# Griffin recurrent block, gated MLP and ReLU MLP with normalisations

A Trainium2 kernel in raw Bass, and a series of changes to it. Each change is traced through the code, then its result is given.

The kernel cuts the tokens into eight chunks of 512 and processes two chunks per loop trip, every second chunk continuing the recurrence of the one before it. Each compute engine runs its own program: a prologue for the first chunk's recurrent part, then periods in which the MLPs of chunk `c` are interleaved with the recurrent part of `after(c)`. Every matmul operand is split into a high and a low FP32R part, and three products are summed in PSUM; hidden units pass through the four-slot `ring` on their way to `units_hi` and `units_lo`. Semaphores alone order the engines and the DMAs, and `at(chunk, per_chunk, n)` turns a step of a chunk into a running count.

## The inputs

The reference program's inputs, by name, type and shape:

~~~text
L0_attn_x: float32 [4, 1024, 256]
L0_attn_norm1_w: float32 [256]
L0_attn_Wx: float32 [256, 256]
L0_attn_Wy: float32 [256, 256]
L0_attn_conv_w: float32 [4, 256]
L0_attn_conv_b: float32 [256]
L0_attn_Wi: float32 [256, 256]
L0_attn_Wa: float32 [256, 256]
L0_attn_lam: float32 [256]
L0_attn_Wo: float32 [256, 256]
L0_attn_norm2_w: float32 [256]
L0_attn_Wg: float32 [256, 1024]
L0_attn_Wu: float32 [256, 1024]
L0_attn_Wd: float32 [1024, 256]
L0_ffn_W1: float32 [256, 1024]
L0_ffn_b1: float32 [1024]
L0_ffn_W2: float32 [1024, 256]
L0_ffn_b2: float32 [256]
~~~

## The kernel

This version passes the check below.

~~~python
from contextlib import ExitStack
import concourse.bass as bass
from concourse import mybir
FP32 = mybir.dt.float32
FP32R = mybir.dt.float32r
ACT = mybir.ActivationFunctionType
ALU = mybir.AluOpType
P = 128
T = 512
TT = T // P
TAPS = 4
LOOKBACK = TAPS - 1
RMS_EPS = 1e-6
LN_EPS = 1e-5
C_CONST = 8.0
GATE_FLOOR = 1e-12
RING = 4
DMA = 16
def at(chunk, per_chunk, n):
    pair, k = chunk
    return pair * (2 * per_chunk) + (k * per_chunk + n)
def before(chunk):
    pair, k = chunk
    return pair, k - 1
def after(chunk):
    pair, k = chunk
    return pair, k + 1
def griffin_mlp_kernel(nc, x, norm1_w, Wx, Wy, conv_w, conv_b, Wi, Wa, lam, Wo, norm2_w, Wg, Wu, Wd,
                       W1, b1, W2, b2, out):
    B, S, D = x.shape
    H = Wg.shape[1]
    KD = D // P
    KH = H // P
    PAIRS = TT // 2
    CHUNKS = B * S // T
    assert S == 2 * T and KD == 2 and 2 * D == T and KH == 2 * RING
    x_dram = x.rearrange("b s d -> (b s) d").rearrange("(c t p) d -> c p t d", t=TT, p=P)
    out_dram = out.rearrange("b s d -> (b s) d").rearrange("(c t p) d -> c p t d", t=2, p=P)
    ctx = ExitStack()
    with ctx:
        def sb(name, shape, dt=FP32):
            return ctx.enter_context(nc.sbuf_tensor(name, shape, dt))
        def sem(name):
            return ctx.enter_context(nc.semaphore(name))
        dram = {"x": Wx, "y": Wy, "a": Wa, "i": Wi, "o": Wo, "g": Wg, "u": Wu, "d": Wd, "1": W1, "2": W2}
        w_hi, w_lo = {}, {}
        for n, w in dram.items():
            w_hi[n] = sb(f"w_{n}_hi", [P, w.shape[0] // P, w.shape[1]], FP32R)
            w_lo[n] = sb(f"w_{n}_lo", [P, w.shape[0] // P, w.shape[1]], FP32R)
        VECS = {"n1": 0, "cb": 2, "lam": 4, "n2": 6, "cw": 8, "b1": 16}
        NV = 16 + KH
        vec_rows = sb("vec_rows", [NV, P])
        vecs = sb("vecs", [P, NV])
        ident = sb("ident", [P, P])
        b2_rows = sb("b2_rows", [P, D])
        minus_half = sb("minus_half", [P, TT])
        half_c = sb("half_c", [P, KD])
        sp = sb("sp", [P, 5, KD])
        xs = [sb(f"xs{i}", [P, TT, D]) for i in range(2)]
        normed = sb("normed", [P, TT, D])
        h1 = sb("h1", [P, TT, D])
        row = sb("row", [P, TT, D])
        ss1 = sb("ss1", [P, TT])
        ss2 = sb("ss2", [P, TT])
        rstd1 = sb("rstd1", [P, TT])
        rstd2 = sb("rstd2", [P, TT])
        ln_stats = sb("ln_stats", [P, TT, 6])
        ln_mv = sb("ln_mv", [P, TT, 2])
        ln_rstd = sb("ln_rstd", [P, TT])
        tT_hi = sb("tT_hi", [P, KD, T], FP32R)
        tT_lo = sb("tT_lo", [P, KD, T], FP32R)
        mT_hi = sb("mT_hi", [P, KD, T], FP32R)
        mT_lo = sb("mT_lo", [P, KD, T], FP32R)
        uT_hi = sb("uT_hi", [P, KD, T], FP32R)
        uT_lo = sb("uT_lo", [P, KD, T], FP32R)
        xv = sb("xv", [P, KD, LOOKBACK + T])
        xb = sb("xb", [P, KD, T])
        decay = sb("decay", [P, KD, T])
        inp = sb("inp", [P, KD, T])
        gy = sb("gy", [P, KD, T])
        xtail = sb("xtail", [P, KD, LOOKBACK])
        h_last = sb("h_last", [P, KD])
        ring = sb("ring", [P, RING, T])
        psum = [ctx.enter_context(nc.psum_tensor(f"psum{i}", [P, T], FP32)) for i in range(8)]
        def vec(name, m):
            return vecs[:, VECS[name] + m:VECS[name] + m + 1]
        vecs_loaded = sem("vecs_loaded")
        b2_loaded = sem("b2_loaded")
        w_loaded = {n: sem(f"w_{n}_loaded") for n in dram}
        hi_split = {n: sem(f"w_{n}_hi_split") for n in dram}
        lo_split = {n: sem(f"w_{n}_lo_split") for n in dram}
        ident_zero = sem("ident_zero")
        ident_ready = sem("ident_ready")
        consts_ready = sem("consts_ready")
        vecs_transposed = sem("vecs_transposed")
        vecs_ready = sem("vecs_ready")
        lam_step = sem("lam_step")
        lam_abs = sem("lam_abs")
        lam_exp = sem("lam_exp")
        x_loaded = [sem(f"x_loaded{i}") for i in range(2)]
        out_stored = sem("out_stored")
        x_squared = sem("x_squared")
        rms1_ms = sem("rms1_ms")
        rms1_rstd = sem("rms1_rstd")
        t_ready = sem("t_ready")
        tT_done = sem("tT_done")
        tT_hi_ready = sem("tT_hi_ready")
        tT_lo_ready = sem("tT_lo_ready")
        wx_done = sem("wx_done")
        xhead_ready = sem("xhead_ready")
        xraw_ready = sem("xraw_ready")
        xtail_saved = sem("xtail_saved")
        tap_done = sem("tap_done")
        taps_added = sem("taps_added")
        xb_hi_ready = sem("xb_hi_ready")
        xb_lo_ready = sem("xb_lo_ready")
        wa_done = sem("wa_done")
        wi_done = sem("wi_done")
        wy_done = sem("wy_done")
        tanh_a_ready = sem("tanh_a_ready")
        tanh_i_ready = sem("tanh_i_ready")
        a_ready = sem("a_ready")
        a_squared = sem("a_squared")
        gate_room = sem("gate_room")
        gate_ready = sem("gate_ready")
        ix_ready = sem("ix_ready")
        b_ready = sem("b_ready")
        h_ready = sem("h_ready")
        h_saved = sem("h_saved")
        gy_ready = sem("gy_ready")
        hy_ready = sem("hy_ready")
        hy_hi_ready = sem("hy_hi_ready")
        hy_lo_ready = sem("hy_lo_ready")
        wo_done = sem("wo_done")
        h1_ready = sem("h1_ready")
        h1_squared = sem("h1_squared")
        rms2_ms = sem("rms2_ms")
        rms2_rstd = sem("rms2_rstd")
        u_ready = sem("u_ready")
        xh_ready = sem("xh_ready")
        uT_done = sem("uT_done")
        uT_hi_ready = sem("uT_hi_ready")
        uT_lo_ready = sem("uT_lo_ready")
        gate_done = sem("gate_done")
        up_done = sem("up_done")
        gelu_ready = sem("gelu_ready")
        gu_ready = sem("gu_ready")
        gu_hi_ready = sem("gu_hi_ready")
        gu_lo_ready = sem("gu_lo_ready")
        wd_done = sem("wd_done")
        s1_ready = sem("s1_ready")
        x1_ready = sem("x1_ready")
        x1T_done = sem("x1T_done")
        x1T_hi_ready = sem("x1T_hi_ready")
        x1T_lo_ready = sem("x1T_lo_ready")
        b2_added = sem("b2_added")
        w1_done = sem("w1_done")
        relu_ready = sem("relu_ready")
        hid_hi_ready = sem("hid_hi_ready")
        hid_lo_ready = sem("hid_lo_ready")
        w2_done = sem("w2_done")
        s2_ready = sem("s2_ready")
        out_ready = sem("out_ready")
        pool_carried = sem("pool_carried")
        dve_carried = sem("dve_carried")
        bn_done = [sem(f"bn{i}_done") for i in (1, 2)]
        mv_done = [sem(f"mv{i}_done") for i in (1, 2)]
        ve_done = [sem(f"ve{i}_done") for i in (1, 2)]
        ln_rstd_ready = [sem(f"ln{i}_rstd_ready") for i in (1, 2)]
        with nc.sbuf_tensor("raw_weights", [P, 4, KD * H], FP32) as raw:
            pass
        units_hi = sb("units_hi", [P, KH, T], FP32R)
        units_lo = sb("units_lo", [P, KH, T], FP32R)
        DD = KD * D
        raw_of = {
            "x": raw[:, 0, 0:DD], "y": raw[:, 0, DD:2 * DD], "a": raw[:, 0, 2 * DD:3 * DD],
            "i": raw[:, 0, 3 * DD:4 * DD], "o": row[:, 0:2, :].rearrange("p t d -> p (t d)"),
            "g": raw[:, 1, :], "u": raw[:, 2, :], "d": raw[:, 3, :], "1": raw[:, 0, :], "2": raw[:, 1, :],
        }
        def raw_w(n, k):
            width = dram[n].shape[1]
            return raw_of[n][:, k * width:(k + 1) * width]
        block = ctx.enter_context(nc.Block())
        @block.sync
        def _(sync):
            def load_x(chunk):
                pair, k = chunk
                sync.dma_start(xs[k % 2][:, :, :],
                               x_dram[bass.ds(pair * 2 + k, 1), :, :, :].rearrange("c p t d -> (c p) t d")
                               ).then_inc(x_loaded[k % 2], DMA)
            def load_w(n):
                kt = dram[n].shape[0] // P
                sync.dma_start(raw_of[n].rearrange("p (k n) -> p k n", k=kt),
                               dram[n].rearrange("(k p) n -> p k n", p=P)).then_inc(w_loaded[n], DMA)
            def store_out(chunk):
                pair, k = chunk
                for q in range(PAIRS):
                    sync.wait_ge(out_ready, at(chunk, 4, 2 * q + 2))
                    sync.dma_start(out_dram[bass.ds(pair * (2 * PAIRS) + (k * PAIRS + q), 1), :, :, :]
                                   .rearrange("c p t d -> (c p) t d"),
                                   row[:, 2 * q:2 * q + 2, :]).then_inc(out_stored, DMA)
            sync.sem_inc(out_stored, DMA)
            load_x((0, 0))
            for src, name, rows in ((norm1_w, "n1", KD), (conv_b, "cb", KD), (lam, "lam", KD),
                                    (norm2_w, "n2", KD), (b1, "b1", KH)):
                sync.dma_start(vec_rows[VECS[name]:VECS[name] + rows, :],
                              src.rearrange("(k p) -> k p", p=P)).then_inc(vecs_loaded, DMA)
            sync.dma_start(vec_rows[VECS["cw"]:VECS["cw"] + TAPS * KD, :],
                          conv_w.rearrange("t (k p) -> (t k) p", p=P)).then_inc(vecs_loaded, DMA)
            for n in ("x", "y", "a", "i", "g", "u", "o", "d"):
                load_w(n)
            load_x((0, 1))
            sync.dma_start(b2_rows[:, :], b2.partition_broadcast(P)).then_inc(b2_loaded, DMA)
            for n in ("x", "y", "a", "i"):
                sync.wait_ge(hi_split[n], KD)
                sync.wait_ge(lo_split[n], KD)
            load_w("1")
            sync.wait_ge(hi_split["g"], KD)
            sync.wait_ge(lo_split["g"], KD)
            load_w("2")
            def period(chunk, more):
                if more:
                    sync.wait_ge(s1_ready, at(chunk, 2, 2))
                    load_x(after(after(chunk)))
                store_out(chunk)
            with sync.Fori(0, CHUNKS // 2 - 1) as pair:
                period((pair, 0), True)
                period((pair, 1), True)
            period((CHUNKS // 2 - 1, 0), False)
            period((CHUNKS // 2 - 1, 1), False)
            sync.wait_ge(out_stored, DMA + CHUNKS * PAIRS * DMA)
        @block.tensor
        def _(pe):
            def product(dst, n, m, hi, lo):
                for k in range(KD):
                    cols = slice(m * P, (m + 1) * P)
                    nc.tensor.matmul(dst, w_hi[n][:, k, cols], hi[:, k, :], start=(k == 0), stop=False)
                    nc.tensor.matmul(dst, w_hi[n][:, k, cols], lo[:, k, :], start=False, stop=False)
                    last = nc.tensor.matmul(dst, w_lo[n][:, k, cols], hi[:, k, :],
                                            start=False, stop=(k == KD - 1))
                return last
            def product_by_tokens(dst, n, tt, hi, lo):
                tiles = dram[n].shape[0] // P
                for k in range(tiles):
                    toks = slice(tt * P, (tt + 1) * P)
                    nc.tensor.matmul(dst, hi[:, k, toks], w_hi[n][:, k, :], start=(k == 0), stop=False)
                    nc.tensor.matmul(dst, hi[:, k, toks], w_lo[n][:, k, :], start=False, stop=False)
                    last = nc.tensor.matmul(dst, lo[:, k, toks], w_hi[n][:, k, :],
                                            start=False, stop=(k == tiles - 1))
                return last
            def transposed(src, done):
                for f in range(KD):
                    for tt in range(TT):
                        last = nc.tensor.transpose(psum[4 + f][:, tt * P:(tt + 1) * P],
                                                   src[:, tt, f * P:(f + 1) * P], ident[:, :])
                    last.then_inc(done, 1)
            def half_bank(bank, tt):
                return psum[bank + tt // 2][:, (tt % 2) * D:(tt % 2 + 1) * D]
            def transpose_t(c):
                pe.wait_ge(uT_lo_ready, at(before(c), 2, 2))
                pe.wait_ge(t_ready, at(c, 4, 4))
                transposed(normed, tT_done)
            def mix_x(c):
                pe.wait_ge(tT_lo_ready, at(c, 2, 2))
                for m in range(KD):
                    product(psum[6 + m][:, :], "x", m, tT_hi, tT_lo).then_inc(wx_done, 1)
            def mix_gates(c):
                pe.wait_ge(xb_lo_ready, at(c, 2, 2))
                for m in range(KD):
                    product(psum[6 + m][:, :], "a", m, mT_hi, mT_lo).then_inc(wa_done, 1)
                for m in range(KD):
                    product(psum[m][:, :], "i", m, mT_hi, mT_lo).then_inc(wi_done, 1)
            def mix_y(c):
                for m in range(KD):
                    pe.wait_ge(tanh_a_ready, at(c, 2, m + 1))
                    product(psum[6 + m][:, :], "y", m, tT_hi, tT_lo).then_inc(wy_done, 1)
            def mix_out(c):
                pe.wait_ge(hy_lo_ready, at(c, 2, 2))
                for tt in range(TT):
                    last = product_by_tokens(half_bank(4, tt), "o", tt, uT_hi, uT_lo)
                    if tt % 2:
                        last.then_inc(wo_done, 1)
            def transpose_u(c):
                pe.wait_ge(u_ready, at(c, 4, 4))
                transposed(normed, uT_done)
            def gate_up(c, m):
                if m == 0:
                    pe.wait_ge(uT_lo_ready, at(c, 2, 2))
                if m >= 2:
                    pe.wait_ge(gu_ready, at(c, 8, m - 1))
                bank = 2 * (m % 2)
                product(psum[bank][:, :], "g", m, uT_hi, uT_lo).then_inc(gate_done, 1)
                product(psum[bank + 1][:, :], "u", m, uT_hi, uT_lo).then_inc(up_done, 1)
            def down(c):
                pe.wait_ge(gu_lo_ready, at(c, 8, 8))
                for tt in range(TT):
                    last = product_by_tokens(half_bank(4, tt), "d", tt, units_hi, units_lo)
                    if tt % 2:
                        last.then_inc(wd_done, 1)
            def transpose_x1(c):
                pe.wait_ge(x1_ready, at(c, 4, 4))
                transposed(row, x1T_done)
            def mlp_up(c, mixing):
                for m in range(KH):
                    if m == 0:
                        pe.wait_ge(x1T_lo_ready, at(c, 2, 2))
                    if m == 2 and mixing:
                        pe.wait_ge(tanh_i_ready, at(after(c), 2, 2))
                    if m >= RING:
                        pe.wait_ge(relu_ready, at(c, 8, m - RING + 1))
                    product(psum[(m + 2) % RING][:, :], "1", m, mT_hi, mT_lo).then_inc(w1_done, 1)
            def mlp_down(c, tiles):
                if tiles[0] == 0:
                    pe.wait_ge(hid_lo_ready, at(c, 8, 8))
                for tt in tiles:
                    last = product_by_tokens(half_bank(6, tt), "2", tt, units_hi, units_lo)
                    if tt % 2:
                        last.then_inc(w2_done, 1)
            def period(c, mixing):
                for m in range(KH - 1):
                    gate_up(c, m)
                if mixing:
                    transpose_t(after(c))
                gate_up(c, KH - 1)
                if mixing:
                    mix_x(after(c))
                down(c)
                if mixing:
                    mix_gates(after(c))
                transpose_x1(c)
                if mixing:
                    mix_y(after(c))
                mlp_up(c, mixing)
                if mixing:
                    mix_out(after(c))
                mlp_down(c, range(TT - 1))
                if mixing:
                    transpose_u(after(c))
                mlp_down(c, range(TT - 1, TT))
            pe.wait_ge(ident_ready, 1)
            pe.wait_ge(vecs_loaded, 6 * DMA)
            nc.tensor.transpose(psum[0][:, 0:NV], vec_rows[:, :], ident[0:NV, 0:NV]).then_inc(vecs_transposed, 1)
            first = (0, 0)
            transpose_t(first)
            pe.wait_ge(lo_split["x"], KD)
            pe.wait_ge(hi_split["x"], KD)
            mix_x(first)
            pe.wait_ge(lo_split["y"], KD)
            pe.wait_ge(hi_split["y"], KD)
            for m in range(KD):
                product(psum[2 + m][:, :], "y", m, tT_hi, tT_lo).then_inc(wy_done, 1)
            for n in ("a", "i"):
                pe.wait_ge(lo_split[n], KD)
                pe.wait_ge(hi_split[n], KD)
            pe.wait_ge(vecs_ready, 1)
            mix_gates(first)
            pe.wait_ge(lo_split["o"], KD)
            pe.wait_ge(hi_split["o"], KD)
            mix_out(first)
            transpose_u(first)
            for n in ("g", "u", "d", "1", "2"):
                pe.wait_ge(lo_split[n], dram[n].shape[0] // P)
                pe.wait_ge(hi_split[n], dram[n].shape[0] // P)
            with pe.Fori(0, CHUNKS // 2 - 1) as pair:
                period((pair, 0), True)
                period((pair, 1), True)
            period((CHUNKS // 2 - 1, 0), True)
            period((CHUNKS // 2 - 1, 1), False)
        @block.scalar
        def _(act):
            def square_x(c):
                pair, k = c
                act.wait_ge(x_loaded[k % 2], pair * DMA + (k // 2 + 1) * DMA)
                for tt in range(TT):
                    last = nc.scalar.activation(normed[:, tt, :], xs[k % 2][:, tt, :], ACT.Square,
                                                accum_out=ss1[:, tt:tt + 1])
                last.then_inc(x_squared, 1)
            def split_hi(dst, bank, done, ready, c):
                for f in range(KD):
                    act.wait_ge(done, at(c, 2, f + 1))
                    nc.scalar.activation(dst[:, f, :], psum[bank + f][:, :], ACT.Copy).then_inc(ready, 1)
            def conv_start(c):
                for m in range(KD):
                    act.wait_ge(wx_done, at(c, 2, m + 1))
                    if m == 0:
                        act.wait_ge(hy_ready, at(before(c), 2, 2))
                    nc.scalar.activation(xv[:, m, LOOKBACK:LOOKBACK + T], psum[6 + m][:, :],
                                         ACT.Copy).then_inc(xraw_ready, 1)
                    nc.scalar.activation(xb[:, m, :], psum[6 + m][:, :], ACT.Identity, bias=vec("cb", m),
                                         scale=vec("cw", LOOKBACK * KD + m)).then_inc(tap_done, 1)
            def xb_hi(c):
                for m in range(KD):
                    act.wait_ge(taps_added, at(c, 6, 4 + m + 1))
                    nc.scalar.activation(mT_hi[:, m, :], xb[:, m, :], ACT.Copy).then_inc(xb_hi_ready, 1)
            def decay_gate(c):
                for m in range(KD):
                    act.wait_ge(wa_done, at(c, 2, m + 1))
                    nc.scalar.activation(decay[:, m, :], psum[6 + m][:, :], ACT.Tanh,
                                         scale=0.5).then_inc(tanh_a_ready, 1)
                for m in range(KD):
                    act.wait_ge(tanh_a_ready, at(c, 2, m + 1))
                    nc.scalar.activation(decay[:, m, :], decay[:, m, :], ACT.Exp, bias=half_c[:, m:m + 1],
                                         scale=half_c[:, m:m + 1]).then_inc(a_ready, 1)
            def square_decay(c):
                act.wait_ge(xtail_saved, at(c, 1, 1))
                for m in range(KD):
                    act.wait_ge(a_ready, at(c, 2, m + 1))
                    nc.scalar.activation(xv[:, m, 0:T], decay[:, m, :], ACT.Square).then_inc(a_squared, 1)
            def input_gate(c):
                for m in range(KD):
                    act.wait_ge(wi_done, at(c, 2, m + 1))
                    nc.scalar.activation(inp[:, m, :], psum[m][:, :], ACT.Tanh,
                                         scale=0.5).then_inc(tanh_i_ready, 1)
            def gate_scale(c):
                for m in range(KD):
                    act.wait_ge(gate_room, at(c, 2, m + 1))
                    nc.scalar.activation(xv[:, m, 0:T], xv[:, m, 0:T], ACT.Sqrt,
                                         scale=-0.25).then_inc(gate_ready, 1)
            def gelu_y(c, bank=6):
                for m in range(KD):
                    act.wait_ge(wy_done, at(c, 2, m + 1))
                    nc.scalar.activation(gy[:, m, :], psum[bank + m][:, :],
                                         ACT.Gelu_apprx_tanh).then_inc(gy_ready, 1)
            def square_h1(c):
                for tt in range(TT):
                    act.wait_ge(h1_ready, at(c, 2, tt // 2 + 1))
                    last = nc.scalar.activation(normed[:, tt, :], h1[:, tt, :], ACT.Square,
                                                accum_out=ss2[:, tt:tt + 1])
                last.then_inc(h1_squared, 1)
            def gelu_gate(c, m):
                act.wait_ge(gate_done, at(c, 8, m + 1))
                if m >= RING:
                    act.wait_ge(gu_lo_ready, at(c, 8, m - RING + 1))
                nc.scalar.activation(ring[:, m % RING, :], psum[2 * (m % 2)][:, :],
                                     ACT.Gelu_apprx_tanh).then_inc(gelu_ready, 1)
            def relu(c, m):
                act.wait_ge(w1_done, at(c, 8, m + 1))
                if m >= RING:
                    act.wait_ge(hid_lo_ready, at(c, 8, m - RING + 1))
                nc.scalar.activation(ring[:, m % RING, :], psum[(m + 2) % RING][:, :], ACT.Relu,
                                     bias=vec("b1", m)).then_inc(relu_ready, 1)
            def period(c, mixing):
                for m in range(KH - 1):
                    gelu_gate(c, m)
                    if m == 1 and mixing:
                        square_x(after(c))
                if mixing:
                    split_hi(tT_hi, 4, tT_done, tT_hi_ready, after(c))
                gelu_gate(c, KH - 1)
                if mixing:
                    conv_start(after(c))
                    xb_hi(after(c))
                    decay_gate(after(c))
                split_hi(mT_hi, 4, x1T_done, x1T_hi_ready, c)
                if mixing:
                    square_decay(after(c))
                    input_gate(after(c))
                    gate_scale(after(c))
                relu(c, 0)
                if mixing:
                    gelu_y(after(c))
                for m in range(1, KH):
                    relu(c, m)
                if mixing:
                    square_h1(after(c))
                    split_hi(uT_hi, 4, uT_done, uT_hi_ready, after(c))
            first = (0, 0)
            square_x(first)
            act.wait_ge(vecs_ready, 1)
            nc.scalar.activation(sp[:, 0, :], vecs[:, VECS["lam"]:VECS["lam"] + KD], ACT.Abs).then_inc(lam_abs, 1)
            act.wait_ge(lam_abs, 1)
            nc.scalar.activation(sp[:, 1, :], sp[:, 0, :], ACT.Exp, scale=-1.0).then_inc(lam_exp, 1)
            split_hi(tT_hi, 4, tT_done, tT_hi_ready, first)
            for n in ("x", "y", "a", "i"):
                act.wait_ge(w_loaded[n], DMA)
                for k in range(KD):
                    if n in "xy":
                        act.wait_ge(vecs_ready, 1)
                        ins = nc.scalar.activation(w_hi[n][:, k, :], raw_w(n, k), ACT.Copy, scale=vec("n1", k))
                    else:
                        ins = nc.scalar.activation(w_hi[n][:, k, :], raw_w(n, k), ACT.Copy)
                    ins.then_inc(hi_split[n], 1)
            conv_start(first)
            gelu_y(first, bank=2)
            xb_hi(first)
            act.wait_ge(consts_ready, 1)
            decay_gate(first)
            square_decay(first)
            input_gate(first)
            gate_scale(first)
            act.preload_act_table(ACT.Gelu_apprx_tanh)
            square_h1(first)
            split_hi(uT_hi, 4, uT_done, uT_hi_ready, first)
            with act.Fori(0, CHUNKS // 2 - 1) as pair:
                period((pair, 0), True)
                period((pair, 1), True)
            period((CHUNKS // 2 - 1, 0), True)
            period((CHUNKS // 2 - 1, 1), False)
        @block.vector
        def _(dve):
            def split_lo(dst, hi, hi_ready, ready, c):
                for f in range(KD):
                    dve.wait_ge(hi_ready, at(c, 2, f + 1))
                    nc.vector.tensor_tensor(dst[:, f, :], psum[4 + f][:, :], hi[:, f, :].bitcast(FP32),
                                            ALU.subtract).then_inc(ready, 1)
            def convolve(c):
                dve.wait_ge(xhead_ready, at(c, 1, 1))
                for step, tap in enumerate(reversed(range(LOOKBACK))):
                    for m in range(KD):
                        if step == 0:
                            dve.wait_ge(xraw_ready, at(c, 2, m + 1))
                            dve.wait_ge(tap_done, at(c, 2, m + 1))
                        else:
                            dve.wait_ge(taps_added, at(c, 6, (step - 1) * KD + m + 1))
                        nc.vector.scalar_tensor_tensor(
                            xb[:, m, :], xv[:, m, tap:tap + T], vec("cw", tap * KD + m), xb[:, m, :],
                            ALU.mult, ALU.add).then_inc(taps_added, 1)
            def xb_lo(c):
                for m in range(KD):
                    dve.wait_ge(xb_hi_ready, at(c, 2, m + 1))
                    nc.vector.tensor_tensor(mT_lo[:, m, :], xb[:, m, :], mT_hi[:, m, :].bitcast(FP32),
                                            ALU.subtract).then_inc(xb_lo_ready, 1)
            def room(c):
                for m in range(KD):
                    dve.wait_ge(a_squared, at(c, 2, m + 1))
                    nc.vector.tensor_scalar(xv[:, m, 0:T], xv[:, m, 0:T], 1.0, -GATE_FLOOR, ALU.subtract,
                                            ALU.min).then_inc(gate_room, 1)
            def scan_input(c):
                for m in range(KD):
                    dve.wait_ge(tanh_i_ready, at(c, 2, m + 1))
                    nc.vector.scalar_tensor_tensor(inp[:, m, :], inp[:, m, :], 1.0, xb[:, m, :], ALU.add,
                                                   ALU.mult).then_inc(ix_ready, 1)
                for m in range(KD):
                    dve.wait_ge(gate_ready, at(c, 2, m + 1))
                    dve.wait_ge(ix_ready, at(c, 2, m + 1))
                    nc.vector.tensor_tensor(inp[:, m, :], inp[:, m, :], xv[:, m, 0:T],
                                            ALU.mult).then_inc(b_ready, 1)
            def scan(c, m):
                begins = c[1] % 2 == 0
                if not begins:
                    dve.wait_ge(h_saved, at(before(c), 2, 2))
                dve.wait_ge(b_ready, at(c, 2, m + 1))
                nc.vector.tensor_tensor_scan(xv[:, m, 0:T], decay[:, m, :], inp[:, m, :],
                                             0.0 if begins else h_last[:, m:m + 1],
                                             ALU.mult, ALU.add).then_inc(h_ready, 1)
            def gated(c):
                for m in range(KD):
                    dve.wait_ge(h_ready, at(c, 2, m + 1))
                    nc.vector.tensor_copy(h_last[:, m:m + 1], xv[:, m, T - 1:T]).then_inc(h_saved, 1)
                    dve.wait_ge(gy_ready, at(c, 2, m + 1))
                    nc.vector.tensor_tensor(gy[:, m, :], gy[:, m, :], xv[:, m, 0:T],
                                            ALU.mult).then_inc(hy_ready, 1)
            def hy_lo(c):
                for m in range(KD):
                    dve.wait_ge(hy_hi_ready, at(c, 2, m + 1))
                    nc.vector.tensor_tensor(uT_lo[:, m, :], gy[:, m, :], uT_hi[:, m, :].bitcast(FP32),
                                            ALU.subtract).then_inc(hy_lo_ready, 1)
            def add_mix(c):
                for q in range(PAIRS):
                    dve.wait_ge(wo_done, at(c, 2, q + 1))
                    nc.vector.tensor_tensor(h1[:, 2 * q:2 * q + 2, :].rearrange("p t d -> p (t d)"),
                                            psum[4 + q][:, :],
                                            xs[c[1] % 2][:, 2 * q:2 * q + 2, :].rearrange("p t d -> p (t d)"),
                                            ALU.add).then_inc(h1_ready, 1)
            def statistics(c, i, q, sum_ready):
                dve.wait_ge(sum_ready, at(c, 2, q + 1))
                for tt in (2 * q, 2 * q + 1):
                    nc.vector.bn_stats(ln_stats[:, tt, :], row[:, tt, :]).then_inc(bn_done[i], 1)
                for tt in (2 * q, 2 * q + 1):
                    dve.wait_ge(bn_done[i], at(c, 4, tt + 1))
                    dve.sem_inc(dve_carried, 1)
                    last = nc.vector.bn_aggr(ln_mv[:, tt, :], ln_stats[:, tt, :])
                last.then_inc(mv_done[i], 1)
            def normalise(c, i, q, ready):
                dve.wait_ge(ln_rstd_ready[i], at(c, 2, q + 1))
                for tt in (2 * q, 2 * q + 1):
                    nc.vector.tensor_scalar(row[:, tt, :], row[:, tt, :], ln_mv[:, tt, 0:1],
                                            ln_rstd[:, tt:tt + 1], ALU.subtract, ALU.mult).then_inc(ready, 1)
            def first_sum(c, q):
                dve.wait_ge(wd_done, at(c, 2, q + 1))
                if q == 0:
                    dve.wait_ge(xh_ready, at(c, 2, 2))
                    dve.wait_ge(out_stored, at(c, 2 * DMA, DMA))
                nc.vector.tensor_tensor(row[:, 2 * q:2 * q + 2, :].rearrange("p t d -> p (t d)"),
                                        psum[4 + q][:, :],
                                        xs[c[1] % 2][:, 2 * q:2 * q + 2, :].rearrange("p t d -> p (t d)"),
                                        ALU.add).then_inc(s1_ready, 1)
            def second_sum(c, q):
                dve.wait_ge(w2_done, at(c, 2, q + 1))
                dve.wait_ge(b2_added, at(c, 4, 2 * q + 2))
                flat = row[:, 2 * q:2 * q + 2, :].rearrange("p t d -> p (t d)")
                nc.vector.tensor_tensor(flat, psum[6 + q][:, :], flat, ALU.add).then_inc(s2_ready, 1)
            def gate_times_up(c, m):
                dve.wait_ge(gelu_ready, at(c, 8, m + 1))
                dve.wait_ge(up_done, at(c, 8, m + 1))
                nc.vector.tensor_tensor(ring[:, m % RING, :], psum[2 * (m % 2) + 1][:, :],
                                        ring[:, m % RING, :], ALU.mult).then_inc(gu_ready, 1)
            def unit_lo(c, m, hi_ready, ready):
                dve.wait_ge(hi_ready, at(c, 8, m + 1))
                nc.vector.tensor_tensor(units_lo[:, m, :], ring[:, m % RING, :],
                                        units_hi[:, m, :].bitcast(FP32), ALU.subtract).then_inc(ready, 1)
            def period(c, mixing):
                n = after(c)
                for m in range(KH):
                    gate_times_up(c, m)
                    if m:
                        unit_lo(c, m - 1, gu_hi_ready, gu_lo_ready)
                    if m == KH - 2 and mixing:
                        split_lo(tT_lo, tT_hi, tT_hi_ready, tT_lo_ready, n)
                unit_lo(c, KH - 1, gu_hi_ready, gu_lo_ready)
                if mixing:
                    convolve(n)
                first_sum(c, 0)
                statistics(c, 0, 0, s1_ready)
                if mixing:
                    xb_lo(n)
                normalise(c, 0, 0, x1_ready)
                first_sum(c, 1)
                statistics(c, 0, 1, s1_ready)
                normalise(c, 0, 1, x1_ready)
                split_lo(mT_lo, mT_hi, x1T_hi_ready, x1T_lo_ready, c)
                if mixing:
                    room(n)
                    scan_input(n)
                    scan(n, 0)
                    scan(n, 1)
                unit_lo(c, 0, hid_hi_ready, hid_lo_ready)
                if mixing:
                    gated(n)
                unit_lo(c, 1, hid_hi_ready, hid_lo_ready)
                if mixing:
                    hy_lo(n)
                for m in range(2, KH):
                    unit_lo(c, m, hid_hi_ready, hid_lo_ready)
                if mixing:
                    add_mix(n)
                second_sum(c, 0)
                statistics(c, 1, 0, s2_ready)
                normalise(c, 1, 0, out_ready)
                if mixing:
                    split_lo(uT_lo, uT_hi, uT_hi_ready, uT_lo_ready, n)
                second_sum(c, 1)
                statistics(c, 1, 1, s2_ready)
                normalise(c, 1, 1, out_ready)
            def weight_lo(n, norm=None):
                for k in range(dram[n].shape[0] // P):
                    dve.wait_ge(hi_split[n], k + 1)
                    hi = w_hi[n][:, k, :].bitcast(FP32)
                    if norm:
                        ins = nc.vector.scalar_tensor_tensor(w_lo[n][:, k, :], raw_w(n, k), vec(norm, k), hi,
                                                             ALU.mult, ALU.subtract)
                    else:
                        ins = nc.vector.tensor_tensor(w_lo[n][:, k, :], raw_w(n, k), hi, ALU.subtract)
                    ins.then_inc(lo_split[n], 1)
            steps = 0
            def lam_stepped(ins):
                nonlocal steps
                steps += 1
                ins.then_inc(lam_step, 1)
                dve.wait_ge(lam_step, steps)
            dve.wait_ge(vecs_transposed, 1)
            nc.vector.tensor_copy(vecs[:, :], psum[0][:, 0:NV]).then_inc(vecs_ready, 1)
            dve.wait_ge(vecs_ready, 1)
            lams = vecs[:, VECS["lam"]:VECS["lam"] + KD]
            e, z, s, poly = (sp[:, i, :] for i in (1, 2, 3, 4))
            dve.wait_ge(lam_exp, 1)
            lam_stepped(nc.vector.tensor_scalar(z, e, 2.0, None, ALU.add))
            lam_stepped(nc.vector.reciprocal(s, z))
            lam_stepped(nc.vector.tensor_tensor(s, s, e, ALU.mult))
            lam_stepped(nc.vector.tensor_tensor(z, s, s, ALU.mult))
            lam_stepped(nc.vector.tensor_scalar(poly, z, 1.0 / 17.0, None, ALU.mult))
            for odd in range(15, 1, -2):
                lam_stepped(nc.vector.scalar_tensor_tensor(poly, poly, 1.0 / odd, z, ALU.add, ALU.mult))
            lam_stepped(nc.vector.scalar_tensor_tensor(poly, poly, 1.0, s, ALU.add, ALU.mult))
            lam_stepped(nc.vector.tensor_scalar(z, lams, 0.0, -0.5 * C_CONST, ALU.max, ALU.mult))
            nc.vector.scalar_tensor_tensor(half_c[:, :], poly, -C_CONST, z, ALU.mult,
                                           ALU.add).then_inc(consts_ready, 1)
            first = (0, 0)
            split_lo(tT_lo, tT_hi, tT_hi_ready, tT_lo_ready, first)
            for n in ("x", "y"):
                weight_lo(n, "n1")
            for n in ("a", "i"):
                weight_lo(n)
            convolve(first)
            xb_lo(first)
            for n in ("g", "u"):
                weight_lo(n, "n2")
            weight_lo("o")
            room(first)
            weight_lo("d")
            scan_input(first)
            for m in range(KD):
                scan(first, m)
            gated(first)
            hy_lo(first)
            weight_lo("1")
            add_mix(first)
            weight_lo("2")
            split_lo(uT_lo, uT_hi, uT_hi_ready, uT_lo_ready, first)
            with dve.Fori(0, CHUNKS // 2 - 1) as pair:
                period((pair, 0), True)
                period((pair, 1), True)
            period((CHUNKS // 2 - 1, 0), True)
            period((CHUNKS // 2 - 1, 1), False)
        @block.gpsimd
        def _(pool):
            def carry():
                pool.sem_inc(pool_carried, 1)
            def rms(c, ss, squared, ms_done, rstd, rstd_ready):
                pool.wait_ge(squared, at(c, 1, 1))
                carry()
                nc.gpsimd.tensor_scalar(rstd[:, :], ss[:, :], 1.0 / D, RMS_EPS, ALU.mult,
                                        ALU.add).then_inc(ms_done, 1)
                pool.wait_ge(ms_done, at(c, 1, 1))
                nc.gpsimd.tensor_tensor(rstd[:, :], rstd[:, :], minus_half[:, :], ALU.pow).then_inc(rstd_ready, 1)
            def norm_t(c):
                rms(c, ss1, x_squared, rms1_ms, rstd1, rms1_rstd)
                pool.wait_ge(uT_done, at(before(c), 2, 2))
                pool.wait_ge(rms1_rstd, at(c, 1, 1))
                carry()
                for tt in range(TT):
                    nc.gpsimd.tensor_scalar(normed[:, tt, :], xs[c[1] % 2][:, tt, :], rstd1[:, tt:tt + 1], 0.0,
                                            ALU.mult, ALU.add).then_inc(t_ready, 1)
            def head(c):
                pool.wait_ge(hy_ready, at(before(c), 2, 2))
                carry()
                if c[1] % 2 == 0:
                    nc.gpsimd.memset(xv[:, :, 0:LOOKBACK], 0.0).then_inc(xhead_ready, 1)
                else:
                    pool.wait_ge(xtail_saved, at(before(c), 1, 1))
                    carry()
                    nc.gpsimd.tensor_copy(xv[:, :, 0:LOOKBACK], xtail[:, :, :]).then_inc(xhead_ready, 1)
            def tail(c):
                pool.wait_ge(xhead_ready, at(c, 1, 1))
                pool.wait_ge(xraw_ready, at(c, 2, 2))
                carry()
                nc.gpsimd.tensor_copy(xtail[:, :, :], xv[:, :, T:T + LOOKBACK]).then_inc(xtail_saved, 1)
            def hy_hi(c, m):
                pool.wait_ge(hy_ready, at(c, 2, m + 1))
                carry()
                nc.gpsimd.tensor_scalar(uT_hi[:, m, :], gy[:, m, :], 1.0, 0.0, ALU.mult,
                                        ALU.add).then_inc(hy_hi_ready, 1)
            def norm_u(c):
                rms(c, ss2, h1_squared, rms2_ms, rstd2, rms2_rstd)
                pool.wait_ge(rms2_rstd, at(c, 1, 1))
                carry()
                for tt in range(TT):
                    nc.gpsimd.tensor_scalar(normed[:, tt, :], h1[:, tt, :], rstd2[:, tt:tt + 1], 0.0,
                                            ALU.mult, ALU.add).then_inc(u_ready, 1)
            def add_x_h1(c):
                for q in range(PAIRS):
                    x_pair = xs[c[1] % 2][:, 2 * q:2 * q + 2, :]
                    nc.gpsimd.tensor_tensor(x_pair, x_pair, h1[:, 2 * q:2 * q + 2, :],
                                            ALU.add).then_inc(xh_ready, 1)
            def ln_scale(c, i, q):
                pool.wait_ge(mv_done[i], at(c, 2, q + 1))
                pair_rstd = ln_rstd[:, 2 * q:2 * q + 2]
                carry()
                nc.gpsimd.tensor_scalar(pair_rstd, ln_mv[:, 2 * q:2 * q + 2, 1], 1.0, LN_EPS, ALU.mult,
                                        ALU.add).then_inc(ve_done[i], 1)
                pool.wait_ge(ve_done[i], at(c, 2, q + 1))
                nc.gpsimd.tensor_tensor(pair_rstd, pair_rstd, minus_half[:, 0:2],
                                        ALU.pow).then_inc(ln_rstd_ready[i], 1)
            def add_b2(c):
                for tt in range(TT):
                    pool.wait_ge(x1T_done, at(c, 2, 2))
                    nc.gpsimd.tensor_tensor(row[:, tt, :], row[:, tt, :], b2_rows[:, :],
                                            ALU.add).then_inc(b2_added, 1)
            def unit_hi(c, m, unit_ready, ready):
                pool.wait_ge(unit_ready, at(c, 8, m + 1))
                carry()
                nc.gpsimd.tensor_scalar(units_hi[:, m, :], ring[:, m % RING, :], 1.0, 0.0, ALU.mult,
                                        ALU.add).then_inc(ready, 1)
            def period(c, mixing):
                n = after(c)
                for m in range(KH):
                    unit_hi(c, m, gu_ready, gu_hi_ready)
                    if m == 2 and mixing:
                        norm_t(n)
                        head(n)
                if mixing:
                    tail(n)
                ln_scale(c, 0, 0)
                ln_scale(c, 0, 1)
                add_b2(c)
                unit_hi(c, 0, relu_ready, hid_hi_ready)
                unit_hi(c, 1, relu_ready, hid_hi_ready)
                if mixing:
                    hy_hi(n, 0)
                    hy_hi(n, 1)
                for m in range(2, KH):
                    unit_hi(c, m, relu_ready, hid_hi_ready)
                if mixing:
                    norm_u(n)
                ln_scale(c, 1, 0)
                if mixing:
                    add_x_h1(n)
                ln_scale(c, 1, 1)
            def weight_hi(n, norm=None):
                width = dram[n].shape[1]
                pool.wait_ge(w_loaded[n], DMA)
                for k in range(dram[n].shape[0] // P):
                    nc.gpsimd.tensor_scalar(w_hi[n][:, k, :], raw_w(n, k), vec(norm, k) if norm else 1.0, 0.0,
                                            ALU.mult, ALU.add).then_inc(hi_split[n], 1)
            nc.gpsimd.memset(ident[:, :], 0.0).then_inc(ident_zero, 1)
            nc.gpsimd.memset(minus_half[:, :], -0.5)
            pool.wait_ge(ident_zero, 1)
            nc.gpsimd.affine_select(out=ident[:, :], in_=ident[:, :], compare_op=ALU.not_equal, fill=1.0,
                                    base=0, pattern=[[-1, P]], channel_multiplier=1).then_inc(ident_ready, 1)
            first = (0, 0)
            norm_t(first)
            head(first)
            tail(first)
            pool.wait_ge(vecs_ready, 1)
            for n in ("g", "u"):
                weight_hi(n, "n2")
            for n in ("o", "d", "1", "2"):
                weight_hi(n)
            for m in range(KD):
                hy_hi(first, m)
            norm_u(first)
            add_x_h1(first)
            pool.wait_ge(b2_loaded, DMA)
            for n in ("g", "u", "d", "1", "2"):
                pool.wait_ge(lo_split[n], dram[n].shape[0] // P)
            with pool.Fori(0, CHUNKS // 2 - 1) as pair:
                period((pair, 0), True)
                period((pair, 1), True)
            period((CHUNKS // 2 - 1, 0), True)
            period((CHUNKS // 2 - 1, 1), False)
_INS = ["L0_attn_x", "L0_attn_norm1_w", "L0_attn_Wx", "L0_attn_Wy", "L0_attn_conv_w", "L0_attn_conv_b",
        "L0_attn_Wi", "L0_attn_Wa", "L0_attn_lam", "L0_attn_Wo", "L0_attn_norm2_w", "L0_attn_Wg",
        "L0_attn_Wu", "L0_attn_Wd", "L0_ffn_W1", "L0_ffn_b1", "L0_ffn_W2", "L0_ffn_b2"]
_OUTS = [((4, 1024, 256), "float32")]
def kernel(**inputs):
    import numpy as _np
    import concourse.bacc as _bacc
    from concourse import mybir as _mybir
    from concourse.bass_utils import run_bass_kernel_spmd as _run
    nc = _bacc.Bacc("TRN2", target_bir_lowering=False, num_devices=1)
    arrays, args = {}, []
    for name in _INS:
        a = _np.ascontiguousarray(inputs[name])
        arrays[f"in_{name}_dram"] = a
        args.append(nc.dram_tensor(f"in_{name}_dram", a.shape, _mybir.dt.from_np(a.dtype), kind="ExternalInput").ap())
    for i, (shape, dtype) in enumerate(_OUTS):
        dt = _mybir.dt.from_np(_np.dtype(dtype))
        args.append(nc.dram_tensor(f"out_{i}_dram", shape, dt, kind="ExternalOutput").ap())
    griffin_mlp_kernel(nc, *args)
    r = _run(nc, [arrays], core_ids=[0])
    got = tuple(r.results[0][f"out_{i}_dram"] for i in range(len(_OUTS)))
    return got[0]
~~~

## The check

Each version is built for the chip and then run in the instruction-level simulator with its race detector on. The run must end, and the outputs must be finite and agree with the reference within bounds. A version can fail by a data race (a PSUM bank conflict among them), a semaphore race, a deadlock, NaN or inf, wrong values, a read of memory that it has not written, or a refusal by the build. The simulator fills memory that was never written with NaN and refuses most reads of bytes that still belong to an earlier tile.

## Change 1, to the kernel above

~~~diff
--- before.py
+++ after.py
@@ -580,7 +580,7 @@
                 dve.wait_ge(wd_done, at(c, 2, q + 1))
                 if q == 0:
                     dve.wait_ge(xh_ready, at(c, 2, 2))
-                    dve.wait_ge(out_stored, at(c, 2 * DMA, DMA))
+                    dve.wait_ge(out_stored, at(before(c), 2 * DMA, 2 * DMA))
                 nc.vector.tensor_tensor(row[:, 2 * q:2 * q + 2, :].rearrange("p t d -> p (t d)"),
                                         psum[4 + q][:, :],
                                         xs[c[1] % 2][:, 2 * q:2 * q + 2, :].rearrange("p t d -> p (t d)"),
@@ -618,19 +618,23 @@
                 first_sum(c, 1)
                 statistics(c, 0, 1, s1_ready)
                 normalise(c, 0, 1, x1_ready)
+                if mixing:
+                    room(n)
                 split_lo(mT_lo, mT_hi, x1T_hi_ready, x1T_lo_ready, c)
                 if mixing:
-                    room(n)
                     scan_input(n)
                     scan(n, 0)
+                unit_lo(c, 0, hid_hi_ready, hid_lo_ready)
+                if mixing:
                     scan(n, 1)
-                unit_lo(c, 0, hid_hi_ready, hid_lo_ready)
+                unit_lo(c, 1, hid_hi_ready, hid_lo_ready)
                 if mixing:
                     gated(n)
-                unit_lo(c, 1, hid_hi_ready, hid_lo_ready)
+                unit_lo(c, 2, hid_hi_ready, hid_lo_ready)
+                unit_lo(c, 3, hid_hi_ready, hid_lo_ready)
                 if mixing:
                     hy_lo(n)
-                for m in range(2, KH):
+                for m in range(4, KH):
                     unit_lo(c, m, hid_hi_ready, hid_lo_ready)
                 if mixing:
                     add_mix(n)
@@ -685,18 +689,18 @@
             xb_lo(first)
             for n in ("g", "u"):
                 weight_lo(n, "n2")
-            weight_lo("o")
             room(first)
-            weight_lo("d")
             scan_input(first)
             for m in range(KD):
                 scan(first, m)
             gated(first)
             hy_lo(first)
+            weight_lo("o")
+            weight_lo("d")
+            add_mix(first)
             weight_lo("1")
-            add_mix(first)
+            split_lo(uT_lo, uT_hi, uT_hi_ready, uT_lo_ready, first)
             weight_lo("2")
-            split_lo(uT_lo, uT_hi, uT_hi_ready, uT_lo_ready, first)
             with dve.Fori(0, CHUNKS // 2 - 1) as pair:
                 period((pair, 0), True)
                 period((pair, 1), True)
~~~

The change rewrites the `out_stored` threshold in `first_sum`, calls `room(n)` ahead of `split_lo(mT_lo, ...)`, spreads `unit_lo` among the scan steps, and reorders the vector prologue's `weight_lo` calls. Two things are to be checked: whether every store still reading `row` has finished when `first_sum` passes `out_stored`, and whether the reordered vector waits form no cycle with `square_decay`, `hy_hi` and `unit_hi`.

`sync.sem_inc(out_stored, DMA)` first brings `out_stored` to 16. Each chunk's `store_out` then adds 16 for `row[:, 0:2, :]` and 16 for `row[:, 2:4, :]`, so chunk (0, 0) ends at 48. For chunk (0, 1) `at(before(c), 2 * DMA, 2 * DMA)` is 32; the initial 16 has dropped out of the threshold.

Between the two stores sync waits only on `out_ready`, so both can be in flight. The Trainium skill's page "DMA: Bandwidth & Descriptors" states that the engine increments of two transfers on one semaphore mix. The count 32 can thus come from either store or from parts of both, and `first_sum` skips this wait for `q == 1`. Both halves of `row` may be rewritten under a store.

`square_decay` follows `split_hi(mT_hi, ...)`, which needs `x1_ready` from `normalise(c, 0, 1, x1_ready)`, issued before `room(n)`. `gated(n)` precedes `unit_lo(c, 2)`, so `hy_hi` gets `hy_ready` before `unit_hi(c, 2)`. No circle forms; the wait at chunk (0, 1) does not identify which store has finished.

Verdict: it fails with a semaphore race.

Result: the version failed with a semaphore race.

~~~text
SemaphoreRace: DVE (I-3061) waits for semaphore $142 out_stored >= 32, which can be met by SP (I-110) (incremented it to 32) and also by SP (I-120) (incremented it to 48): on hardware the wait may pass after either.
~~~

## Change 2, to the kernel above

~~~diff
--- before.py
+++ after.py
@@ -451,19 +451,23 @@
                     conv_start(after(c))
                     xb_hi(after(c))
                     decay_gate(after(c))
+                    input_gate(after(c))
                 split_hi(mT_hi, 4, x1T_done, x1T_hi_ready, c)
                 if mixing:
-                    square_decay(after(c))
-                    input_gate(after(c))
                     gate_scale(after(c))
-                relu(c, 0)
-                if mixing:
                     gelu_y(after(c))
-                for m in range(1, KH):
+                for m in range(KH):
                     relu(c, m)
                 if mixing:
                     square_h1(after(c))
                     split_hi(uT_hi, 4, uT_done, uT_hi_ready, after(c))
+            for src, name, rows in ((norm1_w, "n1", KD), (conv_b, "cb", KD), (lam, "lam", KD),
+                                    (norm2_w, "n2", KD), (b1, "b1", KH)):
+                act.dma_start(vec_rows[VECS[name]:VECS[name] + rows, :],
+                              src.rearrange("(k p) -> k p", p=P)).then_inc(vecs_loaded, DMA)
+            act.dma_start(vec_rows[VECS["cw"]:VECS["cw"] + TAPS * KD, :],
+                          conv_w.rearrange("t (k p) -> (t k) p", p=P)).then_inc(vecs_loaded, DMA)
+            act.dma_start(b2_rows[:, :], b2.partition_broadcast(P)).then_inc(b2_loaded, DMA)
             first = (0, 0)
             square_x(first)
             act.wait_ge(vecs_ready, 1)
~~~

The change moves `input_gate` before `split_hi(mT_hi, ...)` in the scalar period, removes `square_decay` there, moves `gelu_y` before `relu(c, 0)`, and issues the vector and `b2` loads from the scalar queue. Two things are to be checked: whether `a_squared` reaches the count each `room(n)` waits for, and whether `vecs_loaded` at `6 * DMA` means no write to `vec_rows` is outstanding.

`square_decay` is the only step that posts `a_squared`, and after the diff only the prologue calls it, giving 2. The first `room(n)` has `n = (0, 1)` and waits for `at(c, 2, m + 1)`, which is 3. That is a shortage that would stop the vector engine, but it lies inside the period.

The scalar program now opens with six `act.dma_start` loads into `vec_rows`, with no wait in front. The sync block still issues its own six loads to the same rows, also with no wait. `norm1_w` goes to rows 0 and 1 from both queues, and nothing orders one write against the other.

The count fails too: twelve loads post 192 while the tensor engine waits for `6 * DMA`, or 96. By the Trainium skill's page "DMA: Bandwidth & Descriptors", a two-row load on these queues runs on two engines and 14 of its 16 are posted at once. Eight such loads give 112 with no data landed. These writes start both programs, so the unordered pair on `vec_rows` is met before the period.

Verdict: it fails with a data race.

Result: the version failed with a data race.

~~~text
RaceCondition: Single-core race (core 0)
WRITE(vec_rows) without proper synchronization with prior op WRITE(vec_rows) that updates vecs_loaded to 16, but this WRITE only waited on vecs_loaded >= 0. Both are SDMA packets (numbered per (queue, engine) ring, over the whole run, in the order their producers registered them): prior is packets on HWDGE queue of Activation (qActDynamicHW) engines 0,1 (#0 on engine 0); current is packets on HWDGE queue of SP (qSPDynamicHW) engines 0,1 (#1 on engine 0): different DMA queues, and nothing but a waited semaphore orders packets across queues. Remedy: wait the earlier DMA's semaphore before issuin [cut]
[cut]
~~~

## Change 3, to the kernel above

~~~diff
--- before.py
+++ after.py
@@ -201,16 +201,9 @@
                                    row[:, 2 * q:2 * q + 2, :]).then_inc(out_stored, DMA)
             sync.sem_inc(out_stored, DMA)
             load_x((0, 0))
-            for src, name, rows in ((norm1_w, "n1", KD), (conv_b, "cb", KD), (lam, "lam", KD),
-                                    (norm2_w, "n2", KD), (b1, "b1", KH)):
-                sync.dma_start(vec_rows[VECS[name]:VECS[name] + rows, :],
-                              src.rearrange("(k p) -> k p", p=P)).then_inc(vecs_loaded, DMA)
-            sync.dma_start(vec_rows[VECS["cw"]:VECS["cw"] + TAPS * KD, :],
-                          conv_w.rearrange("t (k p) -> (t k) p", p=P)).then_inc(vecs_loaded, DMA)
-            for n in ("x", "y", "a", "i", "g", "u", "o", "d"):
+            for n in ("x", "y", "a", "i", "g", "u", "d", "o"):
                 load_w(n)
             load_x((0, 1))
-            sync.dma_start(b2_rows[:, :], b2.partition_broadcast(P)).then_inc(b2_loaded, DMA)
             for n in ("x", "y", "a", "i"):
                 sync.wait_ge(hi_split[n], KD)
                 sync.wait_ge(lo_split[n], KD)
@@ -456,10 +449,8 @@
                     square_decay(after(c))
                     input_gate(after(c))
                     gate_scale(after(c))
-                relu(c, 0)
-                if mixing:
                     gelu_y(after(c))
-                for m in range(1, KH):
+                for m in range(KH):
                     relu(c, m)
                 if mixing:
                     square_h1(after(c))
@@ -623,14 +614,17 @@
                     room(n)
                     scan_input(n)
                     scan(n, 0)
+                unit_lo(c, 0, hid_hi_ready, hid_lo_ready)
+                if mixing:
                     scan(n, 1)
-                unit_lo(c, 0, hid_hi_ready, hid_lo_ready)
+                unit_lo(c, 1, hid_hi_ready, hid_lo_ready)
                 if mixing:
                     gated(n)
-                unit_lo(c, 1, hid_hi_ready, hid_lo_ready)
+                unit_lo(c, 2, hid_hi_ready, hid_lo_ready)
+                unit_lo(c, 3, hid_hi_ready, hid_lo_ready)
                 if mixing:
                     hy_lo(n)
-                for m in range(2, KH):
+                for m in range(4, KH):
                     unit_lo(c, m, hid_hi_ready, hid_lo_ready)
                 if mixing:
                     add_mix(n)
@@ -807,6 +801,13 @@
             pool.wait_ge(ident_zero, 1)
             nc.gpsimd.affine_select(out=ident[:, :], in_=ident[:, :], compare_op=ALU.not_equal, fill=1.0,
                                     base=0, pattern=[[-1, P]], channel_multiplier=1).then_inc(ident_ready, 1)
+            for src, name, rows in ((norm1_w, "n1", KD), (conv_b, "cb", KD), (lam, "lam", KD),
+                                    (norm2_w, "n2", KD), (b1, "b1", KH)):
+                pool.dma_start(vec_rows[VECS[name]:VECS[name] + rows, :],
+                              src.rearrange("(k p) -> k p", p=P)).then_inc(vecs_loaded, DMA)
+            pool.dma_start(vec_rows[VECS["cw"]:VECS["cw"] + TAPS * KD, :],
+                          conv_w.rearrange("t (k p) -> (t k) p", p=P)).then_inc(vecs_loaded, DMA)
+            pool.dma_start(b2_rows[:, :], b2.partition_broadcast(P)).then_inc(b2_loaded, DMA)
             first = (0, 0)
             norm_t(first)
             head(first)
~~~

The change moves the vector and `b2` loads from the sync queue to the gpsimd queue, loads `d` before `o`, runs `gelu_y` before `relu(c, 0)`, and interleaves `unit_lo` with the scan steps. Two things are to be checked: whether `unit_lo(c, 2)` and `unit_lo(c, 3)` before `hy_lo(n)` leave no wait cycle with `hy_hi`, and whether `vecs_loaded` at `6 * DMA` covers all writes to `vec_rows`.

`gated(n)` stands ahead of `unit_lo(c, 2)` and posts `hy_ready` twice, which is all that `hy_hi(n, 0)` and `hy_hi(n, 1)` need on gpsimd after `unit_hi(c, 1)`. `unit_lo(c, 2)` and `unit_lo(c, 3)` need `relu(c, 2)` and `relu(c, 3)`; with `m < RING` these wait on `w1_done` alone. The four products behind them have no `relu_ready` wait, and the one at `m == 2` waits on `tanh_i_ready`, posted earlier. `gelu_y`, now ahead of `relu(c, 0)`, needs `mix_y`, issued before `mlp_up`. None of these steps waits on `hy_lo(n)`, so no circle closes.

The six sync loads are gone and six gpsimd loads post 16 each, 96 in all. They fill rows 0-1, 2-3, 4-5, 6-7, 16-23 and 8-15, so no two overlap. Since 96 is the whole supply, `pe.wait_ge(vecs_loaded, 6 * DMA)` passes only with every row landed. `b2_loaded` has one load and one wait for 16. `d` and `o` sit in `raw` and `row` with separate `w_loaded` semaphores, so their order is free.

Verdict: it passes the check.

Result: the version passed the check.

## Change 4, on top of change 3

~~~diff
--- before.py
+++ after.py
@@ -779,10 +779,13 @@
                 add_b2(c)
                 unit_hi(c, 0, relu_ready, hid_hi_ready)
                 unit_hi(c, 1, relu_ready, hid_hi_ready)
+                unit_hi(c, 2, relu_ready, hid_hi_ready)
                 if mixing:
                     hy_hi(n, 0)
+                unit_hi(c, 3, relu_ready, hid_hi_ready)
+                if mixing:
                     hy_hi(n, 1)
-                for m in range(2, KH):
+                for m in range(4, KH):
                     unit_hi(c, m, relu_ready, hid_hi_ready)
                 if mixing:
                     norm_u(n)
~~~

The change reorders the gpsimd period so that `unit_hi(c, 2)` precedes `hy_hi(n, 0)` and `unit_hi(c, 3)` precedes `hy_hi(n, 1)`. Two things are to be checked: whether `relu_ready` can reach the count for `unit_hi(c, 3)` without any step that waits on `hy_hi(n, 1)`, and whether each `ring` slot is read by `unit_hi` and `unit_lo` before `relu` rewrites it.

`unit_hi(c, 3)` waits for the chunk's fourth `relu_ready`. On the scalar engine `relu(c, 0)` to `relu(c, 3)` wait only on `w1_done`, because the `hid_lo_ready` wait begins at `m >= RING`, which is 4. On the tensor engine `mlp_up` issues products 0 to 3 with no `relu_ready` wait; `m == 2` adds only `tanh_i_ready`. The `gelu_y` in front needs `wy_done` from `mix_y`. So the fourth relu depends on nothing behind `hy_hi(n, 1)`. `hy_hi(n, 0)` needs `gated(n)`, which stands after `unit_lo(c, 1)`, and that needs only `unit_hi(c, 1)`, earlier on gpsimd.

`relu(c, m)` with `m` from 4 to 7 waits for `hid_lo_ready` at `m - RING + 1`, the mark of `unit_lo(c, m - 4)`. That step waited on `hid_hi_ready` from `unit_hi(c, m - 4)`, so both readers of the slot are done. Slots 0 to 3 last held gated units; `down(c)` waits for all eight `gu_lo_ready`, and `mlp_up` follows it on the tensor engine. `w1_done` therefore comes after those reads, and every slot is free when rewritten.

Verdict: it passes the check.

Result: the version passed the check.

## Change 5, to the kernel above

~~~diff
--- before.py
+++ after.py
@@ -456,10 +456,8 @@
                     square_decay(after(c))
                     input_gate(after(c))
                     gate_scale(after(c))
-                relu(c, 0)
-                if mixing:
                     gelu_y(after(c))
-                for m in range(1, KH):
+                for m in range(KH):
                     relu(c, m)
                 if mixing:
                     square_h1(after(c))
~~~

The change moves `gelu_y(after(c))` ahead of `relu(c, 0)` in the scalar period, so that all the `relu` calls run in one loop. Two things are to be checked: whether `wy_done` can reach the count `gelu_y` waits for without any `relu(c, m)` having run, and whether all earlier readers of `gy` have finished when `gelu_y` writes it.

`gelu_y(after(c))` waits for `wy_done` at 1 and 2 within its chunk, posted by the two products of `mix_y`. The tensor period issues `mix_y` before `mlp_up(c, mixing)`, and its own wait is `tanh_a_ready`, posted by `decay_gate` earlier in the scalar period. The steps in front of it, `mix_gates` and `transpose_x1`, wait on `xb_lo_ready` and `x1_ready`; none waits on chunk `c`'s `relu_ready`. After `gelu_y`, `relu(c, 0)` needs a product that waits on `x1T_lo_ready`, posted by `split_lo(mT_lo, ...)` ahead of `room(n)`, and on no relu, since `mlp_up` looks at `relu_ready` only from `m >= RING`. Both counts are reachable.

The earlier contents of `gy` belong to chunk `c` and are read by `gated(c)`, `hy_hi(c, m)` and `hy_lo(c)`. `hy_lo(c)` waits on `hy_hi_ready`, and `hy_hi` on `hy_ready`, so two `hy_lo_ready` mean all three have read. `mix_out(c)` waited for those two, and it stands before `mix_y(after(c))` on the tensor engine, where the Trainium skill's page "TensorE: Matmul & The Clock Gate" has matmuls completing in program order. `wy_done` thus implies that `gy` is free.

Verdict: it passes the check.

Result: the version passed the check.

## Change 6, on top of change 3

~~~diff
--- before.py
+++ after.py
@@ -614,17 +614,14 @@
                     room(n)
                     scan_input(n)
                     scan(n, 0)
+                    scan(n, 1)
                 unit_lo(c, 0, hid_hi_ready, hid_lo_ready)
                 if mixing:
-                    scan(n, 1)
+                    gated(n)
                 unit_lo(c, 1, hid_hi_ready, hid_lo_ready)
                 if mixing:
-                    gated(n)
-                unit_lo(c, 2, hid_hi_ready, hid_lo_ready)
-                unit_lo(c, 3, hid_hi_ready, hid_lo_ready)
-                if mixing:
                     hy_lo(n)
-                for m in range(4, KH):
+                for m in range(2, KH):
                     unit_lo(c, m, hid_hi_ready, hid_lo_ready)
                 if mixing:
                     add_mix(n)
@@ -779,10 +776,13 @@
                 add_b2(c)
                 unit_hi(c, 0, relu_ready, hid_hi_ready)
                 unit_hi(c, 1, relu_ready, hid_hi_ready)
+                unit_hi(c, 2, relu_ready, hid_hi_ready)
                 if mixing:
                     hy_hi(n, 0)
+                unit_hi(c, 3, relu_ready, hid_hi_ready)
+                if mixing:
                     hy_hi(n, 1)
-                for m in range(2, KH):
+                for m in range(4, KH):
                     unit_hi(c, m, relu_ready, hid_hi_ready)
                 if mixing:
                     norm_u(n)
~~~

The change puts both scans before `unit_lo(c, 0)`, moves `gated` and `hy_lo` ahead of `unit_lo(c, 1)` and `unit_lo(c, 2)` respectively, and places `unit_hi(c, 2)` and `unit_hi(c, 3)` before `hy_hi(n, 0)` and `hy_hi(n, 1)`. Two things are to be checked: whether `relu(c, 3)` can complete with `hid_lo_ready` advanced only by `unit_lo(c, 0)` and `unit_lo(c, 1)`, and whether `scan(n, 1)` reads `h_last` before `gated(n)` overwrites it.

On the vector engine `hy_lo(n)` stands after `unit_lo(c, 1)`, and its second half needs `hy_hi(n, 1)`, which gpsimd now places after `unit_hi(c, 3)`. That step needs `relu(c, 3)`. `relu` waits on `hid_lo_ready` only when `m >= RING`, and 3 is below 4, so `relu(c, 3)` asks for no `unit_lo` at all. Its product is issued in `mlp_up` without a `relu_ready` wait, and `tanh_i_ready` for `m == 2` comes from `input_gate`, earlier on the scalar engine. `hy_hi(n, 0)` and `hy_hi(n, 1)` get `hy_ready` from `gated(n)`, which of the chunk's second-MLP `unit_lo` steps has only `unit_lo(c, 0)` before it. The chain ends without returning to `hy_lo(n)`.

`scan(n, 1)` reads `h_last[:, 1:2]` only when the chunk is the second of a sequence, after `h_saved` shows both copies of the previous chunk. `gated(n)` writes that column after `dve.wait_ge(h_ready, at(c, 2, m + 1))`, and with `m = 1` this is the mark of `scan(n, 1)` itself. The copy with `m = 0` writes the other column. Each read of `h_last` precedes its overwrite.

Verdict: it passes the check.

Result: the version passed the check.
